# A change to a kernel

A Trainium2 kernel in raw Bass. Each change is traced through the code before it is run; then its result is given, and at the end why.

## The inputs

The reference program's inputs, by name, type and shape:

~~~text
x: float32 [3125, 32]
src: int32 [100000]
dst: int32 [100000]
edge_attr_4: float32 [100000, 4]
L0_gnn_W1: float32 [64, 64]
L0_gnn_b1: float32 [64]
L0_gnn_W2: float32 [64, 128]
L0_gnn_b2: float32 [128]
L0_gnn_W3: float32 [128, 64]
L0_gnn_b3: float32 [64]
L0_gnn_W4: float32 [64, 32]
L0_gnn_b4: float32 [32]
L2_gnn_weight: float32 [32, 32]
L2_gnn_bias: float32 [32]
L3_gnn_Wl1: float32 [32, 256]
L3_gnn_Wr1: float32 [32, 256]
L3_gnn_att1: float32 [8, 32]
L3_gnn_b1: float32 [32]
L3_gnn_g1: float32 [32]
L3_gnn_be1: float32 [32]
L3_gnn_Wl2: float32 [32, 256]
L3_gnn_Wr2: float32 [32, 256]
L3_gnn_att2: float32 [8, 32]
L3_gnn_b2: float32 [32]
L3_gnn_g2: float32 [32]
L3_gnn_be2: float32 [32]
L3_gnn_Wl3: float32 [32, 256]
L3_gnn_Wr3: float32 [32, 256]
L3_gnn_att3: float32 [8, 32]
L3_gnn_b3: float32 [32]
L3_gnn_g3: float32 [32]
L3_gnn_be3: float32 [32]
~~~

## The kernel

This version passes the check below. Parts that the changes do not touch are left out, as marked.

~~~python
from contextlib import ExitStack
import numpy as np
import concourse.bass as bass
from concourse import mybir
ALU = mybir.AluOpType
ACT = mybir.ActivationFunctionType
AX = mybir.AxisListType
F32 = mybir.dt.float32
BF16 = mybir.dt.bfloat16
I32 = mybir.dt.int32
F16 = mybir.dt.float16
P = 128
# ... lines 13 to 20 left out
SLOTS = 2 * STEPS
G = SLOTS // 8
# ... lines 23 to 26 left out
H = 8
HC = H * C
LAYERS = 3
PIECES = 16
PIECE = 4
CHUNK = PIECES * PIECE
CHUNKS = SLOTS // CHUNK
Q = SLOTS // PIECES
LAG = 10
# ... lines 36 to 46 left out
ZC = HC + H
HK = C + 1
PC = H * HK
NT = -(-(W * P) // 512)
YT = -(-2 * W // 4)
assert G % 4 == 0 and SLOTS % CHUNK == 0 and Q % 4 == 0 and G == 8 * CHUNKS
def build(nc, x, edge_blocks, L0, W_gcn, b_gcn, gat, out):
    with ExitStack() as ctx:
        def sb(name, shape, dt=F32):
            return ctx.enter_context(nc.sbuf_tensor(name, shape, dt))
        def sem(name):
            return ctx.enter_context(nc.semaphore(name))
        ps = ctx.enter_context(nc.psum_tensor("ps", [P, 8, 512], F32))
# ... lines 60 to 63 left out
        X = sb("X", [P, W, C])
# ... lines 65 to 83 left out
        xT = sb("xT", [P, 2, 512])
        ident = sb("ident", [P, P])
        identb = sb("identb", [P, P], BF16)
        iota = sb("iota", [P, P])
        ones = sb("ones", [P, P])
        w1 = sb("w1", [P, P])
        w2 = sb("w2", [P, 2, P])
        w3 = sb("w3", [P, HID])
        w4 = sb("w4", [HID, C])
        bcol = sb("bcol", [P, 2])
        b3row = sb("b3row", [P, HID])
        b4row = sb("b4row", [P, C])
        wg = sb("wg", [C, C])
        bgrow = sb("bgrow", [P, C])
        wcat = [sb(f"wcat{l}", [P, 2, ZC]) for l in range(LAYERS)]
# ... lines 99 to 105 stand in the diff
        zeros = sb("zeros", [P, P], BF16)
        lself = sb("lself", [P, W, H])
        bn = sb("bn", [P, 3, C])
        ahead = sb("ahead", [1, 2, H, PIECES + 1])
        behind = sb("behind", [1, 2, H, PIECES + 1])
        state = sb("state", [1, 2, H, PIECES + 1])
        staterow = sb("staterow", [1, 2, P])
        carrycol = sb("carrycol", [P, 2])
        anyF = sb("anyF", [P, CHUNKS])
        anyR = sb("anyR", [P, CHUNKS])
        firsts = sb("firsts", [1, 2, CHUNKS])
        first_hot = sb("first_hot", [P, CHUNKS])
        first_old = sb("first_old", [P, CHUNKS])
# ... lines 119 to 129 left out
        powers = [nodecol[:, 2, :], nodecol[:, 4, :], nodecol[:, 2, :], nodecol[:, 7, :], nodecol[:, 2, :]] \
            + [bn[:, 1, :]] * LAYERS + [nodecol[:, 2, :]]
# ... lines 132 to 159 left out
        sltmp = xT[:, :, :].rearrange("p a b -> p (a b)")[:, 0:SLOTS]
# ... lines 161 to 178 left out
        prodself = o0[:, 0:W * HC].rearrange("p (w c) -> p w c", w=W)
# ... lines 180 to 185 left out
        rz = o2[:, 0:2048].rearrange("p (k c) -> p k c", k=4)
        xs = o2[:, 2048:2048 + 2 * CHUNK * HK].rearrange("p (a n j c) -> p a n j c", a=2, n=8, j=8)
        endmax = o0[:, 512:1024]
        ysum = o2[:, 0:W * HC].rearrange("p (w k) -> p w k", w=W)
        yself = o1[:, 0:W * HC].rearrange("p (w k) -> p w k", w=W)
        yT = o0
        XT, Z, LG, PB, AG, MISC = 0, 1, 3, 4, 5, 7
        x_in, x_zeroed, zeros_made = sem("x_in"), sem("x_zeroed"), sem("zeros_made")
        exp_asked, exp_done = sem("exp_asked"), sem("exp_done")
        weights_in, weights_zeroed = sem("weights_in"), sem("weights_zeroed")
# ... lines 196 to 204 left out
        slots_copied = sem("slots_copied")
        flags_spread = sem("flags_spread")
        flags_turned = sem("flags_turned")
        flags_copied = sem("flags_copied")
        table_ready = sem("table_ready")
        table_stored = sem("table_stored")
        idx_made = sem("idx_made")
        gathered = [sem(f"gathered{b}") for b in range(2)]
        hot_made, hotb_made = sem("hot_made"), sem("hotb_made")
        hot_stored = [sem(f"hot_stored{b}") for b in range(2)]
        hot_in = [sem(f"hot_in{q}") for q in range(2)]
        firsts_made, firsts_spread = sem("firsts_made"), sem("firsts_spread")
        att_spread = sem("att_spread")
        halves_in = [sem(f"halves_in{b}") for b in range(2)]
        x_made, xt_ready, xs_kept = sem("x_made"), sem("xt_ready"), sem("xs_kept")
        rz_made, l_summed, lg_copied = sem("rz_made"), sem("l_summed"), sem("lg_copied")
        heads_made, tails_turned = sem("heads_made"), sem("tails_turned")
        carry_made, cols_turned = sem("carry_made"), sem("cols_turned")
        d_made, lasts_made, e_made = sem("d_made"), sem("lasts_made"), sem("e_made")
        weight_made, fall_made, fdiag_made = sem("weight_made"), sem("fall_made"), sem("fdiag_made")
        weight_turned, lasts_turned, endmax_copied = sem("weight_turned"), sem("lasts_turned"), sem("endmax_copied")
        fall_spread, self_added = sem("fall_spread"), sem("self_added")
        pm_made, att_summed, att_added = sem("pm_made"), sem("att_summed"), sem("att_added")
        hot_turned = sem("hot_turned")
        turned_made = sem("turned_made")
        turned_stored = [sem(f"turned_stored{b}") for b in range(2)]
        turned_in = [sem(f"turned_in{b}") for b in range(2)]
        xwin_in = [sem(f"xwin_in{b}") for b in range(2)]
        xd_summed = sem("xd_summed")
        x_turned = sem("x_turned")
        xT_copied = sem("xT_copied")
        h1_summed, h1_made = sem("h1_summed"), sem("h1_made")
# ... lines 237 to 249 left out
        z_summed = sem("z_summed")
# ... lines 251 to 279 left out
        n_gat = {3 + l: l for l in range(LAYERS)}
# ... lines 281 to 308 left out
        def _(pool):
# ... lines 310 to 327 left out
            for l in range(LAYERS):
# ... lines 329 to 354 left out
        def sp_attention(sp, l):
# ... lines 356 to 377 left out
            for u in range(G + LAG):
                if u + 2 < G:
                    rows_for(u + 2)
                if 0 <= u + 2 - LAG < G:
                    hot_for(u + 2 - LAG)
# ... lines 383 to 398 left out
        def _(sp):
# ... lines 400 to 406 left out
            sp.dma_start(X[:, 0:W - 1, :], x[0:(W - 1) * P, :].rearrange("(w p) c -> p w c", p=P)).then_inc(x_in, 16)
            sp.dma_start(X[0:LAST, W - 1, :], x[(W - 1) * P:N, :]).then_inc(x_in, 16)
# ... lines 409 to 419 left out
            for l in range(LAYERS):
                store_table(sp, 3 + l)
                sp_attention(sp, l)
            sp.wait_ge(table_ready, 4 + LAYERS)
            sp.dma_start(out[0:(W - 1) * P, :].rearrange("(w p) c -> p w c", p=P), X[:, 0:W - 1, :]).then_inc(out_stored, 16)
            sp.dma_start(out[(W - 1) * P:N, :], X[0:LAST, W - 1, :]).then_inc(out_stored, 16)
            sp.wait_ge(out_stored, 32)
        weights = [
            (w1[0:C, 0:HID], L0[0][C:2 * C, :]), (w1[2 * C:3 * C, HID:P], L0[0][C:2 * C, :]),
            (w1[C:2 * C, 0:HID], L0[0][0:C, :]), (w1[3 * C:4 * C, HID:P], L0[0][0:C, :]),
            (w1less[C:2 * C, :], L0[0][C:2 * C, :]), (w1less[3 * C:4 * C, :], L0[0][C:2 * C, :]),
            (w2[0:HID, 0, :], L0[2]), (w2[HID:P, 1, :], L0[2]), (w3[:, :], L0[4]), (w4[:, :], L0[6]),
# ... lines 432 to 437 left out
        for l, (Wl, Wr, att, bias, gamma, beta) in enumerate(gat):
            flat = att.rearrange("h c -> (h c)")
            weights += [(wcat[l][k * C:(k + 1) * C, k // 2, 0:HC], (Wl, Wr)[k % 2]) for k in range(4)]
            weights += [(attblk[l][hh * C:(hh + 1) * C, t, 3 * H + 4 * t + hh:3 * H + 4 * t + hh + 1],
                         att[4 * t + hh, :].rearrange("(p a) -> p a", a=1))
                        for t in range(2) for hh in range(4)]
            weights += [(wsum[l][:, 0:HC], Wr), (attrow[l][:, :], flat.partition_broadcast(P))]
# ... lines 445 to 447 left out
        def act_pass0(act):
# ... lines 449 to 454 left out
            def front2(i, b):
                act.wait_ge(x_turned, 2 * i + b + 3)
                act.activation(xT[:, b, :], ps[:, 3, :], ACT.Copy).then_inc(xT_copied, 1)
# ... lines 458 to 464 left out
            def back(i, b):
                g = 2 * i + b
                act.wait_ge(h1_summed, g + 1)
                act.activation(h1, ps[:, 4, :], ACT.Relu, bias=bcol[:, 0:1]).then_inc(h1_made, 1)
            def back2(i, b):
                g = 2 * i + b
                act.wait_ge(h2_summed, g + 1)
                act.activation(h2, ps[:, 5:7, :].rearrange("p k c -> p (k c)"), ACT.Relu, bias=bcol[:, 1:2]
# ... lines 473 to 475 left out
                    back(*k)
                    back2(*k)
                if f:
                    front2(*f)
                    widen(*f, behind is not None)
                if ahead:
                    front(*ahead)
            pipelined_by_three(act, steps)
        def act_attention(act, l):
            def keep(g):
                act.wait_ge(gathered[g % 2], 128 * ((1 + l) * HALF + g // 2 + 1))
                act.activation(xs[:, (g // 8) % 2, g % 8, :, 0:C], rows[:, g % 2, :, 0:C], ACT.Copy).then_inc(xs_kept, 1)
# ... lines 488 to 499 stand in the diff
                    act.wait_ge(att_summed, 4 * (l * G + k - 1))
                to = px[k % 2].rearrange("p (a j) c -> p a j c", a=2)
                act.activation(to[:, :, :, PC:PC + H],
                               endmax.rearrange("p (j a r) -> p a j r", j=4, a=2)[:, :, :, H * n:H * n + H],
                               ACT.Copy).then_inc(pm_made, 1)
            keep(0)
            turn(0)
            for u in range(G + LAG):
                phase, done = u % 8, u // 8 - 1
                if phase == 0 and 0 <= done < CHUNKS:
                    act.wait_ge(l_summed, 4 * (l * G + 8 * done + 8))
                    act.activation(lg, ps[:, LG, :], ACT.Copy).then_inc(lg_copied, 1)
                if phase == 2 and 0 <= done < CHUNKS:
                    act.wait_ge(lasts_turned, l * CHUNKS + done + 1)
# ... lines 514 to 526 stand in the diff
                    act.wait_ge(e_made, l * CHUNKS + done + 1)
                    act.activation(fall[:, :], fall[:, :], ACT.Exp).then_inc(fall_made, 1)
                if u + 1 < G:
                    keep(u + 1)
                    turn(u + 1)
        def act_degree(act):
            for g in range(G):
                b = g % 2
                if g >= 2:
                    act.wait_ge(degree_step, g - 1)
                for j in range(8):
                    last_ = act.activation(srchot[:, b, j, 0:P], iota[:, :], ACT.Abs, bias=src_b[:, 8 * g + j:8 * g + j + 1])
                last_.then_inc(src_abs, 1)
                act.wait_ge(src_abs, g + 1)
                act.activation(srchot[:, b, :, 0:P], srchot[:, b, :, 0:P], ACT.Relu, bias=ones[:, 0:1], scale=-1.0
                               ).then_inc(src_hot, 1)
        def act_small(act, n, rows_, to):
            act.wait_ge(small_turned, n + 1)
            for k in range(NT):
                c = min(512, W * P - 512 * k)
                act.activation(to[0:rows_, 512 * k:512 * k + c], ps[0:rows_, k, 0:c], ACT.Copy
                               ).then_inc(small_copied, 1)
        def act_root(act, n):
            act.wait_ge(root_asked, n + 1)
# ... lines 551 to 557 stand in the diff
                act.wait_ge(flags_turned, n + 1)
                tile = (newF, newR)[n // (Q // 4)]
                k = n % (Q // 4)
                act.activation(tile[:, 4 * k:4 * k + 4, :].rearrange("p g e -> p (g e)"), ps[:, n % 8, :], ACT.Copy
                               ).then_inc(flags_copied, 1)
            act_pass0(act)
            act_small(act, 0, HID, nodeT)
            for n in range(2):
                act_root(act, n)
            act_degree(act)
            for n in range(2, 4):
                act_root(act, n)
            act_small(act, 1, C, nodeT)
            act_root(act, 4)
            for l in range(LAYERS):
# ... lines 573 to 581 left out
            act_root(act, 5 + LAYERS)
# ... lines 583 to 598 left out
        def pe_pass0(pe):
# ... lines 600 to 612 left out
            def back_a(i, b):
                g = 2 * i + b
                pe.wait_ge(xT_copied, g + 1)
                pe.matmul(ps[:, 4, :], w1[:, :], xT[:, b, :], start=True, stop=True).then_inc(h1_summed, 1)
            def back_b(i, b):
                pe.wait_ge(h1_made, 2 * i + b + 1)
                for q in range(2):
                    mm = pe.matmul(ps[:, 5 + q, :], w2[:, q, :], h1, start=True, stop=True)
# ... lines 621 to 642 left out
        def pe_convolution(pe, pas):
            base, dbase = (pas - 1) * NP, (pas - 1) * ND
            def read(i):
# ... lines 646 to 650 left out
                for j in range(2):
                    at = (2 * (i % 4) + j) * P
                    for k in range(FOLD):
                        n = len(range(k, W, FOLD)) * C
                        for s in range(3):
                            mm = pe.matmul(ps[:, GB + i % 2, 224 * j:224 * j + n], bt[b][:, k, at:at + P],
                                           tabparts[:, k::FOLD, (2 + s) * C:(3 + s) * C],
                                           start=(k == 0 and s == 0), stop=(k == FOLD - 1 and s == 2),
                                           skip_group_check=True)
# ... lines 660 to 683 left out
            def degree(g):
                pe.wait_ge(src_hot, g + 1)
                pe.wait_ge(grp_hot, g + 1)
                for j in range(8):
                    mm = pe.matmul(ps[:, DEG, 0:W], srchot[:, g % 2, j, 0:P], srchot[:, g % 2, j, P:P + W],
                                   start=False, stop=False, skip_group_check=True)
                mm.then_inc(degree_step, 1)
            pe.wait_ge(table_ready, pas + 1)
            if pas == 1:
                pe.wait_ge(zeros_made, 1)
                pe.wait_ge(grp_hot, 1)
                pe.matmul(ps[:, DEG, 0:W], zeros[:, 0:P], zeros[:, 0:W], start=True, stop=False, skip_group_check=True)
# ... lines 696 to 707 left out
            if pas == 1:
                pe.matmul(ps[:, DEG, 0:W], zeros[:, 0:P], zeros[:, 0:W], start=False, stop=True,
                          skip_group_check=True).then_inc(degree_summed, 1)
        def pe_attention(pe, l):
            def rows_in(g):
# ... lines 713 to 717 left out
                for j in range(4):
                    for s in range(3):
                        for side in range(2):
                            q, at = 64 * side, 4 * side + j
                            m1 = pe.matmul(ps[q:q + C, XT, j * P:(j + 1) * P],
                                           rowparts[b][:, at, 2 * C + s * C:2 * C + (s + 1) * C], identb[:, :],
                                           start=(s == 0), stop=(s == 2))
                            m2 = pe.matmul(ps[q + C:q + 2 * C, XT, j * P:(j + 1) * P],
                                           xwin[:, b, 2 * side + j // 2, s * C:(s + 1) * C],
                                           turned[:, b, at * P:(at + 1) * P], start=(s == 0), stop=(s == 2))
                            if j == 3 and s == 2:
                                m1.then_inc(x_made, 1)
# ... lines 730 to 754 stand in the diff
                    pe.wait_ge(hot_in[b], 32 * (l * HALF + k // 2 + 1))
                    pe.wait_ge(pm_made, l * G + k + 1)
                pe.wait_ge(px_made, 2 * (l * G + k) + side + 1)
                pe.wait_ge(att_added, 4 * (l * G + k) + 2 * side)
                for i in range(2):
                    for j in range(2):
                        mm = pe.matmul(ps[:, AG + i, 0:PC + H], hot[:, b, 4 * side + 2 * i + j, :],
                                       px[b][:, 4 * side + 2 * i + j, :], start=(j == 0), stop=(j == 1))
                    mm.then_inc(att_summed, 1)
            pe.wait_ge(zn_read, (l + 1) * W)
            rows_in(0)
            for u in range(G + LAG):
                phase, done, k = u % 8, u // 8 - 1, u - LAG
                at = l * CHUNKS + done
                ends = 0 <= done < CHUNKS
                if u < G:
                    z_half(u, 0)
                if 0 <= k < G:
                    sums_half(k, 0)
                if phase == 2 and ends and done > 0:
                    pe.wait_ge(fdiag_made, at + 1)
# ... lines 776 to 782 stand in the diff
                    rows_in(u + 1)
                if phase == 0 and ends:
                    pe.wait_ge(heads_made, at + 1)
                    for m, col in enumerate((upto[:, 511:512], anyF[:, done:done + 1], most_[:, 0:1],
                                             anyR[:, done:done + 1])):
                        pe.transpose(ps[0:1, MISC, m * P:(m + 1) * P], col, ident[:, :]).then_inc(tails_turned, 1)
                if phase == 1 and ends:
                    pe.wait_ge(weight_made, at + 1)
                    if at > 0:
                        pe.wait_ge(px_made, 2 * (l * G + 8 * done))
                    for m in range(4):
                        mm = pe.transpose(ps[:, PB, m * P:(m + 1) * P], weight[:, m * P:(m + 1) * P], ident[:, :])
# ... lines 795 to 820 left out
        def pe_self_sums(pe, l):
            for w in range(W):
                if w >= 8:
                    pe.wait_ge(zn_read, l * W + w - 7)
                pe.matmul(ps[:, w % 8, 0:ZC], nodeC[0:C, w * P:(w + 1) * P], wsum[l][:, :],
# ... lines 826 to 846 left out
        def _(pe):
# ... lines 848 to 878 left out
            pe.matmul(ps[:, 2, 0:2 * CHUNKS], ones[0:1, :], firsts[:, :, :].rearrange("p a b -> p (a b)"),
# ... lines 880 to 882 left out
            for l in range(LAYERS):
                pe_small(pe, 2 + l, X, C, None, nodeC)
# ... lines 885 to 889 left out
        def down(ap, k):
            return ap.unsqueeze(1).broadcast_to([ap.shape[0], k, ap.shape[1]])
        @block.vector
        def _(v):
            chain = [0]
            def link(ins):
                chain[0] += 1
                ins.then_inc(linked, 1)
                v.wait_ge(linked, chain[0])
            def tt(o, a, b, op):
                link(v.tensor_tensor(o, a, b, op))
            def ts(o, a, s1, s2, op0, op1=ALU.bypass):
                link(v.tensor_scalar(o, a, s1, s2, op0, op1))
            def stt(o, a, s_, b, op0, op1):
                link(v.scalar_tensor_tensor(o, a, s_, b, op0, op1))
            def cp(o, a):
                link(v.tensor_copy(o, a))
            asked = [0]
            def rsqrt():
# ... lines 909 to 913 left out
                link(v.reciprocal(r_, r_))
                tt(t_, x_, r_, ALU.mult)
                tt(t_, t_, r_, ALU.mult)
                ts(t_, t_, -0.5, 1.5, ALU.mult, ALU.add)
                tt(x_, r_, t_, ALU.mult)
            def layernorm(of):
                mean, var = nodecol[:, 1, :], nodecol[:, 2, :]
                link(v.tensor_reduce(mean, of, AX.X, ALU.add))
                ts(mean, mean, 1.0 / C, None, ALU.mult)
                tt(T2[:, :, :], of, wide(mean, C), ALU.subtract)
                tt(rest[:, :, :], T2[:, :, :], T2[:, :, :], ALU.mult)
                link(v.tensor_reduce(var, rest[:, :, :], AX.X, ALU.add))
                ts(var, var, 1.0 / C, EPS, ALU.mult, ALU.add)
                rsqrt()
                tt(X[:, :, :], T2[:, :, :], wide(var, C), ALU.mult)
            def give_table(of):
                hi, mid, lo = (tabparts[:, :, (2 + k) * C:(3 + k) * C] for k in range(3))
                cp(tab[:, :, 0:C], of)
                cp(hi, of)
                tt(T2[:, :, :], of, hi, ALU.subtract)
                cp(mid, T2[:, :, :])
                tt(T2[:, :, :], T2[:, :, :], mid, ALU.subtract)
                cp(lo, T2[:, :, :])
# ... lines 937 to 939 left out
                        (slice(16, W), ps[:, 0, 0:(W - 16) * C].rearrange("p (w c) -> p w c", c=C))]
            def make_hot(i, b, to, made, line=iota[:, :]):
                v.tensor_tensor(to[:, b, :, :], wide(dloc[:, bass.ds(16 * i + 8 * b, 8)], P),
                                down(line, 8), ALU.is_equal).then_inc(made, 1)
            def add_steps(pas, i, b, banks, cols, between=()):
                g = pas * G + 2 * i + b
                code = v.value_load(packed[0:1, bass.ds(2 * i + b, 1)], min_val=0, max_val=(1 << 20) - 1)
                windows = [window_of(v, code, k) for k in range(4)]
                v.wait_ge(agg_summed, g + 1)
                for k, w in enumerate(windows):
                    at = acc[:, bass.ds(w, 1), 0:cols].rearrange("p a c -> p (a c)")
                    v.wait_ge(acc_added, 4 * g + k + 1)
# ... lines 952 to 958 stand in the diff
            v.memset(zeros[:, :], 0.0).then_inc(zeros_made, 1)
            v.wait_ge(edges_in, 32)
            v.wait_ge(x_zeroed, 2)
            cp(dst_all, dst_i)
            for w in range(1, W):
                link(v.tensor_scalar(junk, dst_all, float(P * w), 0.0, ALU.is_lt, ALU.add, accum_out=win[:, 0, w:w + 1]))
            v.sem_inc(counts_made, 1)
            before, blk0, blk1, steps, some = (win[:, k, :] for k in range(1, 6))
            ends, starts, shift, incr = (win[:, k, :] for k in range(6, 10))
            link(v.memset(before[:, 0:1], 0.0))
            link(v.memset(before[:, W:W + 1], float(E)))
            v.wait_ge(counts_summed, 1)
            cp(before[:, 1:W], ps[:, 0, 0:W - 1])
            cp(win_i[:, 0, :], before)
            ts(win_i[:, 0, :], win_i[:, 0, :], 8, None, ALU.arith_shift_right)
            cp(blk0, win_i[:, 0, :])
            ts(win_i[:, 1, :], before, float(BLOCK - 1), None, ALU.add)
            ts(win_i[:, 1, :], win_i[:, 1, :], 8, None, ALU.arith_shift_right)
            cp(blk1, win_i[:, 1, :])
# ... lines 978 to 981 left out
            link(v.tensor_tensor_scan(ends[:, 0:W], ones[:, 0:W], steps[:, 0:W], 0.0, ALU.mult, ALU.add))
            link(v.memset(starts[:, 0:1], 0.0))
            cp(starts[:, 1:W + 1], ends[:, 0:W])
            tt(shift, blk0, starts, ALU.subtract)
            tt(incr[:, 0:W], shift[:, 1:W + 1], shift[:, 0:W], ALU.subtract)
            link(v.memset(step_win, 0.0))
            cp(step_blk, step_no)
            for w in range(W):
                ts(step_tmp, step_no, ends[:, w:w + 1], None, ALU.is_ge)
                tt(step_win, step_win, step_tmp, ALU.add)
                stt(step_blk, step_tmp, incr[:, w:w + 1], step_blk, ALU.mult, ALU.add)
            ts(step_blk, step_blk, float(BLOCKS - 1), 0.0, ALU.min, ALU.max)
            cp(block_no[:, :], step_blk[:, STEPS:STEPS + 4])
            v.sem_inc(steps_made, 1)
            ts(step_tmp, step_win, float(W - 1), None, ALU.min)
            quad = step_tmp[0:1, 0:STEPS].rearrange("p (g k) -> p g k", k=4)
            code = win[0:1, :, :].rearrange("p a b -> p (a b)")[:, 0:G]
            stt(code, quad[:, :, 3], 32.0, quad[:, :, 2], ALU.mult, ALU.add)
            stt(code, code, 32.0, quad[:, :, 1], ALU.mult, ALU.add)
            stt(code, code, 32.0, quad[:, :, 0], ALU.mult, ALU.add)
            cp(packed[:, :], code)
            pairs = step_tmp[0:1, 0:STEPS].rearrange("p (c a n k) -> p c a n k", c=CHUNKS, a=2, n=8)
            code = code.rearrange("p (c n) -> p c n", n=8)
            stt(code, pairs[:, :, 1, :, 1], 32.0, pairs[:, :, 1, :, 0], ALU.mult, ALU.add)
            stt(code, code, 32.0, pairs[:, :, 0, :, 1], ALU.mult, ALU.add)
            stt(code, code, 32.0, pairs[:, :, 0, :, 0], ALU.mult, ALU.add)
            cp(packed2[:, :].rearrange("p (c n) -> p c n", n=8), code)
            v.wait_ge(blocks_in, 64)
            for g in range(4):
                cp(blocks_f[:, g, :], blocks_i[:, g, :])
            v.sem_inc(blocks_floated, 1)
            for g in range(4):
                ts(r_int, blocks_i[:, g, 0:BLOCK], SPAN - 1, None, ALU.bitwise_and)
                cp(r_half[:, g, :], r_int)
            v.sem_inc(r_made, 1)
            for g in range(4):
                ns = min(P, STEPS - P * g)
                for r, to in enumerate((src, dstf, prevf, nextf)):
                    v.wait_ge(slots_turned, 2 * g + r // 2 + 1)
                    for hf in range(2):
                        k = (r % 2) * 2 + hf
                        cp(to.rearrange("p (s f) -> p s f", f=2)[:, P * g:P * g + ns, hf],
                           ps[:, 2 * g + r // 2, k * P:k * P + ns])
            stt(dloc[:, :].rearrange("p (s f) -> p s f", f=2), wide(step_win[:, 0:STEPS], 2), -float(P),
                dstf.rearrange("p (s f) -> p s f", f=2), ALU.mult, ALU.add)
            ts(sltmp, dloc[:, :], 0.0, None, ALU.is_ge)
            stt(valid, dloc[:, :], float(P - 1), sltmp, ALU.is_le, ALU.mult)
            ts(gone, valid, 1.0, BIG, ALU.subtract, ALU.mult)
            tt(prevf, dstf, prevf, ALU.not_equal)
            tt(last, dstf, nextf, ALU.not_equal)
            for flag, to in ((prevf, spreads[0]), (last, spreads[1])):
                of = flag.rearrange("p (c r q) -> p c q r", c=CHUNKS, r=PIECES)
                to = to.rearrange("p (c q) r h -> p c q r h", c=CHUNKS)
                for q in range(PIECE):
                    ts(to[:, :, q, :, :], of[:, :, q, :].unsqueeze(3).broadcast_to([P, CHUNKS, PIECES, H]), -BIG, None,
                       ALU.mult)
            v.sem_inc(flags_spread, 1)
            cp(idx[:, :], src)
            v.sem_inc(idx_made, 1)
            slint = sltmp.bitcast(I32)
            cp(slint, src)
            ts(slint, slint, 7, None, ALU.arith_shift_right)
            cp(src_a, slint)
            stt(src_b, src_a, float(P), src, ALU.mult, ALU.subtract)
            tt(src_a, src_a, gone, ALU.add)
            cp(slint, src)
            ts(slint, slint, 9, None, ALU.arith_shift_right)
            cp(grp, slint)
            for k in range(FOLD):
                ts(lanes[:, k:k + 1], lane[:, 0:1], float(P * k), None, ALU.add)
            v.wait_ge(weights_in, 16 * len(weights))
            for q in (1, 3):
                at = w1[q * C:(q + 1) * C, (q // 2) * HID:(q // 2 + 1) * HID]
# ... lines 1055 to 1062 stand in the diff
            v.wait_ge(table_stored, 16)
            v.wait_ge(flags_copied, 2 * Q // 4)
            link(v.memset(acc[:, :, 0:HID + 1], 0.0))
            link(v.memset(h3[:, :, HID:HID + 1], 1.0))
            def bias0(i, b):
                g = 2 * i + b
                v.wait_ge(h3_summed, g + 1)
                v.tensor_tensor(h3[:, :, 0:HID], ps[:, 7, :].rearrange("p (j c) -> p j c", j=8),
                                down(b3row[:, :], 8), ALU.add).then_inc(h3_biased, 1)
                v.wait_ge(h3_biased, g + 1)
                v.tensor_scalar(h3[:, :, 0:HID], h3[:, :, 0:HID], 0.0, None, ALU.max).then_inc(h3_made, 1)
            def steps0(ahead, f, k, behind):
                if ahead:
# ... lines 1076 to 1091 left out
            cp(count, acc[:, :, HID])
            ts(most, count, 1.0, None, ALU.max)
            link(v.reciprocal(inv, most))
            cp(rs, most)
            ts(empty[:, :], count, 0.0, -BIG, ALU.is_equal, ALU.mult)
            v.wait_ge(small_summed, 1)
            tt(T1[:, :, :], wide(count, C), down(b4row[:, :], W), ALU.mult)
# ... lines 1099 to 1101 left out
            tt(T1[:, :, :], T1[:, :, :], X[:, :, :], ALU.add)
            layernorm(T1[:, :, :])
            rsqrt()
            ts(dis, count, 0.0, None, ALU.is_gt)
            tt(dis, dis, rs, ALU.mult)
            summed = acc[:, :, GROUPS * C:(GROUPS + 1) * C]
            def gcn(pas):
                base, dbase = (pas - 1) * NP, (pas - 1) * ND
                link(v.memset(acc[:, :, 0:GROUPS * C], 0.0))
                cp(ps[:, IOTA, 0:P], iota[:, :])
# ... lines 1112 to 1120 left out
                def stationary(d, k):
# ... lines 1122 to 1124 left out
                    if k == 0:
# ... lines 1126 to 1130 left out
                        link(v.tensor_tensor(gmask[:, b, :, :], wide(grp[:, 8 * g:8 * g + 8], GROUPS),
                                             down(iota[:, 0:GROUPS], 8), ALU.is_equal))
# ... lines 1133 to 1146 left out
                def plain_one_hot(p_):
# ... lines 1148 to 1150 left out
                    v.tensor_tensor(hotb[:, at % 2, :, :], wide(dloc[:, 8 * g:8 * g + 8], P), down(ps[:, IOTA, 0:P], 8),
# ... lines 1152 to 1158 left out
                def degree_groups(g):
                    if g >= 2:
                        v.wait_ge(degree_step, g - 1)
                    v.tensor_tensor(srchot[:, g % 2, :, P:P + W], wide(src_a[:, 8 * g:8 * g + 8], W),
                                    down(ps[:, IOTA, 0:W], 8), ALU.is_equal).then_inc(grp_hot, 1)
# ... lines 1164 to 1173 left out
                        pick(i)
                        if i > 0:
                            add_dense(i - 1)
                    else:
                        plain_one_hot(i + 1)
                        add_plain(i)
                    while pas == 1 and counted < G and (counted - 2) * len(ITEMS) < (n + 1) * G:
                        degree_groups(counted)
                        counted += 1
                add_dense(NS - 1)
                v.wait_ge(*order[0])
                link(v.tensor_reduce(summed, acc[:, :, 0:GROUPS * C].rearrange("p w (k c) -> p w c k", k=GROUPS), AX.X, ALU.add))
# ... lines 1186 to 1199 stand in the diff
                ts(attrow[l][:, :], attrow[l][:, :], 0.8, None, ALU.mult)
            gcn(1)
            tt(T1[:, :, :], summed, wide(dis, C), ALU.mult)
            tt(T1[:, :, :], T1[:, :, :], X[:, :, :], ALU.add)
            layernorm(T1[:, :, :])
            v.wait_ge(degree_summed, 1)
            ts(out_rs, ps[:, 7, 0:W], 1.0, None, ALU.max)
            rsqrt()
            tt(T1[:, :, :], X[:, :, :], wide(out_rs, C), ALU.mult)
            give_table(T1[:, :, :])
            v.wait_ge(flags_copied, 2 * Q // 4)
            for f, to in ((newF, anyF), (newR, anyR)):
                link(v.tensor_reduce(to[:, :], f[:, :, :].rearrange("p (c q) e -> p c (q e)", c=CHUNKS), AX.X, ALU.min))
            cp(firsts[:, 0, :], dloc[0:1, :].rearrange("p (c s) -> p c s", c=CHUNKS)[:, :, 0])
            ts(firsts[:, 1, :], newF[0:1, :, :].rearrange("p (c q) e -> p c (q e)", c=CHUNKS)[:, :, 0], -1.0, None,
# ... lines 1215 to 1217 left out
            ts(first_hot[:, :], ps[:, 2, 0:CHUNKS], lane[:, 0:1], None, ALU.is_equal)
            cp(first_old[:, :], ps[:, 2, CHUNKS:2 * CHUNKS])
            for k, t in enumerate((ahead, behind)):
                link(v.memset(t[:, :, :, :], -BIG))
            gcn(2)
            tt(T1[:, :, :], summed, wide(rs, C), ALU.mult)
            v.sem_inc(small_asked, 1)
            v.wait_ge(small_summed, 2)
            for w, o in out_parts():
                tt(T2[:, w, :], o, down(bgrow[:, :], w.stop - w.start), ALU.add)
            stt(T1[:, :, :], T2[:, :, :], 0.0, X[:, :, :], ALU.max, ALU.add)
            layernorm(T1[:, :, :])
            cp(X0[:, :, :], X[:, :, :])
            def attention(l):
# ... lines 1232 to 1237 stand in the diff
                        v.wait_ge(weight_turned, l * CHUNKS + k // 8 + 1)
                    v.wait_ge(xs_kept, l * G + k + 1)
                    to = px[k % 2][:, 4 * side:4 * side + 4, 0:PC].rearrange("p j (h k) -> p j h k", k=HK)
                    at = ps[:, PB, :].rearrange("p (j a r) -> p a j r", j=4, a=2)[:, side, :, H * n:H * n + H]
                    v.tensor_tensor(to, at.unsqueeze(3).broadcast_to([P, 4, H, HK]),
                                    xs[:, (k // 8) % 2, n, 4 * side:4 * side + 4, :].unsqueeze(2).broadcast_to([P, 4, H, HK]),
                                    ALU.mult).then_inc(px_made, 1)
                def add(k, side, windows):
                    for i in range(2):
                        m = 4 * (l * G + k) + 2 * side + i
                        at = acc[:, bass.ds(windows[2 * side + i], 1), 0:PC + H].rearrange("p a c -> p (a c)")
                        v.wait_ge(att_summed, m + 1)
# ... lines 1250 to 1258 left out
                def exchange(c):
                    at = l * CHUNKS + c
                    v.wait_ge(tails_turned, 4 * at + 4)
                    got = ps[0:1, MISC, :].rearrange("p (s k r h) -> p s k h r", s=2, k=2, r=PIECES)
                    cp(ahead[:, :, :, 1:PIECES + 1], got[:, 0, :, :, :])
                    cp(behind[:, :, :, 0:PIECES], got[:, 1, :, :, :])
                    lines = [t.rearrange("p h r -> p (h r)") for t in (ahead[:, 0, :, :], ahead[:, 1, :, :],
                                                                       behind[:, 0, :, :], behind[:, 1, :, :],
                                                                       state[:, 0, :, :], state[:, 1, :, :])]
                    link(v.tensor_tensor_scan(lines[4], lines[1], lines[0], -BIG, ALU.add, ALU.max))
                    link(v.tensor_tensor_scan(lines[5][:, ::-1], lines[3][:, ::-1], lines[2][:, ::-1], -BIG, ALU.add, ALU.max))
                    rows_ = staterow[:, :, :].rearrange("p k (r h) -> p k h r", h=H)
                    cp(rows_[:, 0, :, :], state[:, 0, :, 0:PIECES])
                    cp(rows_[:, 1, :, :], state[:, 1, :, 1:PIECES + 1])
                    if c < CHUNKS - 1:
                        cp(ahead[:, 0, :, 0:1], state[:, 0, :, PIECES:PIECES + 1])
# ... lines 1275 to 1285 stand in the diff
                    v.scalar_tensor_tensor(lasts, newR[:, 4 * c:4 * c + 4, :].rearrange("p q e -> p (q e)"), -1.0, most_,
                                           ALU.is_lt, ALU.mult).then_inc(lasts_made, 1)
                    tt(fall[:, :], carrycol[0:H, 0:1], most_[0:H, 0:1], ALU.subtract)
                    v.tensor_scalar(fall[:, :], fall[:, :], 0.0, first_old[0:H, c:c + 1], ALU.min, ALU.mult).then_inc(e_made, 1)
                for u in range(8, G + LAG):
# ... lines 1291 to 1297 stand in the diff
                    windows = found(k) if 0 <= k < G else None
                    if phase == 2 and ends and c > 0:
                        at = acc[:, bass.ds(windows[0], 1), 0:PC].rearrange("p a (h k) -> p (a h) k", k=HK)
                        v.wait_ge(att_added, 4 * (l * G + k))
                        link(v.tensor_tensor(at, at, fscale[:, :].unsqueeze(2).broadcast_to([P, H, HK]), ALU.mult))
# ... lines 1303 to 1308 stand in the diff
                        if windows:
# ... lines 1310 to 1321 stand in the diff
                        weigh(k + 1, 0)
                        if windows:
                            add(k, 1, windows)
                        weigh(k + 1, 1)
# ... lines 1326 to 1335 stand in the diff
                give_table(X[:, :, :])
                v.sem_inc(small_asked, 1)
                for w in range(W):
                    v.wait_ge(zn_summed, l * W + w + 1)
                    stt(prodself[:, w, :], ps[:, w % 8, 0:HC], 0.0, attrow[l][:, :], ALU.max, ALU.mult)
                    v.tensor_copy(lself[:, w, :], ps[:, w % 8, HC:ZC]).then_inc(zn_read, 1)
                selfsum = selfcol[:, 0, :, :]
                v.wait_ge(table_stored, 16 * (l + 4))
                link(v.tensor_reduce(selfsum.rearrange("p w h -> p (w h)"),
                                     prodself.rearrange("p w (h c) -> p (w h) c", h=H), AX.X, ALU.add))
                v.wait_ge(zn_read, (l + 1) * W)
                tt(lself[:, :, :], lself[:, :, :], selfsum, ALU.add)
                v.sem_inc(self_added, 1)
                link(v.memset(acc[:, :, :], 0.0))
                link(v.memset(xs[:, :, :, :, C:HK], 1.0))
# ... lines 1351 to 1362 left out
                link(v.reciprocal(m, a))
                stt(s0, m, 1.0 / H, s0, ALU.mult, ALU.mult)
                stt(s1, m, 1.0 / H, s1, ALU.mult, ALU.mult)
# ... lines 1366 to 1369 left out
                tt(z4, X[:, :, :].unsqueeze(2).broadcast_to([P, W, H, C]),
# ... lines 1371 to 1374 left out
                for w, o in out_parts():
                    tt(T1[:, w, :], o, down(brow[l][:, 0, :], w.stop - w.start), ALU.add)
                if l < LAYERS - 1:
                    stt(T1[:, :, :], T1[:, :, :], 0.01, T1[:, :, :], ALU.mult, ALU.max)
                tt(T1[:, :, :], T1[:, :, :], X[:, :, :], ALU.add)
                ts(T1[:, W - 1, :], T1[:, W - 1, :], lastmask[:, 0:1], None, ALU.mult)
                link(v.tensor_reduce(bn[:, 0, :], T1[:, :, :].rearrange("p w c -> p c w"), AX.X, ALU.add))
                v.sem_inc(bn_asked, 1)
                v.wait_ge(bn_summed, 2 * l + 1)
                ts(bn[:, 0, :], ps[:, 1, 0:C], 1.0 / N, None, ALU.mult)
                tt(T2[:, :, :], T1[:, :, :], down(bn[:, 0, :], W), ALU.subtract)
                ts(T2[:, W - 1, :], T2[:, W - 1, :], lastmask[:, 0:1], None, ALU.mult)
                tt(rest[:, :, :], T2[:, :, :], T2[:, :, :], ALU.mult)
                link(v.tensor_reduce(bn[:, 0, :], rest[:, :, :].rearrange("p w c -> p c w"), AX.X, ALU.add))
                v.sem_inc(bn_asked, 1)
                v.wait_ge(bn_summed, 2 * l + 2)
                ts(bn[:, 1, :], ps[:, 2, 0:C], 1.0 / N, EPS, ALU.mult, ALU.add)
                rsqrt()
                tt(bn[:, 2, :], bn[:, 1, :], brow[l][:, 1, :], ALU.mult)
                tt(T2[:, :, :], T2[:, :, :], down(bn[:, 2, :], W), ALU.mult)
                tt(X[:, :, :], T2[:, :, :], down(brow[l][:, 2, :], W), ALU.add)
            tt(T1[:, :, :], X[:, :, :], X0[:, :, :], ALU.add)
            layernorm(T1[:, :, :])
            v.sem_inc(table_ready, 1)
def kernel(**inputs):
# ... lines 1400 to 1419 left out
    gat = [[given(f"{k}{l}", inputs[f"L3_gnn_{k}{l}"]) for k in ("Wl", "Wr", "att", "b", "g", "be")]
           for l in range(1, LAYERS + 1)]
# ... lines 1422 to 1425 left out
~~~

## The check

Each version is built for the chip and then run in the instruction-level simulator with its race detector on. The run must end, and the outputs must be finite and agree with the reference within bounds. A version can fail by a data race, a semaphore race, a deadlock, NaN or inf, wrong values, a read of memory that it has not written, or a refusal by the build. The simulator fills memory that was never written with NaN and refuses most reads of bytes that still belong to an earlier tile.

## Change 1, to the kernel above

~~~diff
--- before.py
+++ after.py
@@ -99,7 +99,6 @@
         wsum = [sb(f"wsum{l}", [C, ZC]) for l in range(LAYERS)]
         wstk = [sb(f"wstk{l}", [P, 2, C]) for l in range(LAYERS)]
         attblk = [sb(f"attblk{l}", [P, 2, 7 * H]) for l in range(LAYERS)]
-        linblk = [sb(f"linblk{l}", [P, 7 * H + P]) for l in range(LAYERS)]
         attrow = [sb(f"attrow{l}", [P, HC]) for l in range(LAYERS)]
         brow = [sb(f"brow{l}", [P, 3, C]) for l in range(LAYERS)]
         w1less = sb("w1less", [P, HID])
@@ -488,12 +487,6 @@
             def turn(g):
                 act.wait_ge(x_made, 4 * (l * G + g + 1))
                 act.activation(xT[:, g % 2, :], ps[:, XT, :], ACT.Copy).then_inc(xt_ready, 1)
-            def leaky(g, t):
-                act.wait_ge(z_summed, 4 * (l * G + g) + 2 * t + 2)
-                if l * G + g > 0:
-                    act.wait_ge(l_summed, 4 * (l * G + g) + 2 * t - 2)
-                for side in range(2):
-                    act.activation(rz[:, 2 * t + side, :], ps[:, Z + side, :], ACT.Relu).then_inc(rz_made, 1)
             def weights_of(k):
                 n = k % 8
                 if k >= 2:
@@ -514,13 +507,9 @@
                     act.activation(endmax, ps[:, MISC, :], ACT.Copy).then_inc(endmax_copied, 1)
                     act.wait_ge(endmax_copied, l * CHUNKS + done + 1)
                     weights_of(8 * done)
-                if u < G:
-                    leaky(u, 0)
                 k = u + 1 - LAG
                 if 0 <= k < G and k % 8 != 0:
                     weights_of(k)
-                if u < G:
-                    leaky(u, 1)
                 if phase == 1 and 0 <= done < CHUNKS:
                     act.wait_ge(d_made, l * CHUNKS + done + 1)
                     act.activation(weight, weight, ACT.Exp).then_inc(weight_made, 1)
@@ -551,7 +540,7 @@
             act.activation(root[:, 0:powers[n].shape[1]], powers[n], ACT.Sqrt).then_inc(root_done, 1)
         @block.scalar
         def _(act):
-            act.wait_ge(weights_zeroed, 2 + 3 * LAYERS)
+            act.wait_ge(weights_zeroed, 2 + 2 * LAYERS)
             for dst, srcw in weights:
                 act.dma_start(dst, srcw).then_inc(weights_in, 16)
             for n in range(2 * Q // 4):
@@ -730,25 +719,21 @@
                                 m2.then_inc(x_made, 1)
             def z_half(g, t):
                 pe.wait_ge(xt_ready, l * G + g + 1)
-                pe.wait_ge(rz_made, 4 * (l * G + g) + 2 * t)
+                pe.wait_ge(rz_made, 2 * (l * G + g) + t)
                 for side in range(2):
                     q = 64 * side
                     pe.matmul(ps[:, Z + side, :], wcat[l][q:q + 64, side, t * P:(t + 1) * P], xT[q:q + 64, g % 2, :],
                               start=True, stop=True).then_inc(z_summed, 1)
-            def linear(g):
-                n = g % 8
-                if n == 0:
-                    pe.wait_ge(lg_copied, l * CHUNKS + g // 8)
-                pe.matmul(ps[:, LG, :], linblk[l][:, (7 - n) * H:(7 - n) * H + P], xT[:, g % 2, :],
-                          start=(n == 0), stop=False, skip_group_check=True)
             def logits_half(g, t):
                 n = g % 8
-                pe.wait_ge(rz_made, 4 * (l * G + g) + 2 * t + 2)
+                pe.wait_ge(rz_made, 2 * (l * G + g) + t + 1)
+                if n == 0 and t == 0:
+                    pe.wait_ge(lg_copied, l * CHUNKS + g // 8)
                 for side in range(2):
                     q = 64 * side + 32 * (n // 4)
                     p_ = (3 - n % 4) * H
                     pe.matmul(ps[q:q + 32, LG, :], attblk[l][:, t, p_:p_ + 4 * H], rz[:, 2 * t + side, :],
-                              start=False, stop=(n % 4 == 3 and t == 1), skip_group_check=True).then_inc(l_summed, 1)
+                              start=(n % 4 == 0 and t == 0), stop=(n % 4 == 3 and t == 1), skip_group_check=True).then_inc(l_summed, 1)
             def sums_half(k, side):
                 b = k % 2
                 if side == 0:
@@ -776,7 +761,6 @@
                     pe.wait_ge(endmax_copied, at + 1)
                     pe.matmul(ps[:, MISC, 0:H], ones[0:H, :], fdiag[:, :], start=True, stop=True).then_inc(fall_spread, 1)
                 if u < G:
-                    linear(u)
                     z_half(u, 1)
                     logits_half(u, 0)
                 if u + 1 < G:
@@ -952,7 +936,7 @@
                     v.tensor_tensor(at, at, banks[k], ALU.add).then_inc(acc_added, 1)
                     if k < len(between):
                         between[k]()
-            for t in [w1[:, :], w2[:, :, :]] + [w[:, :, :] for w in wcat] + [w[:, :, :] for w in attblk] + [w[:, :] for w in linblk]:
+            for t in [w1[:, :], w2[:, :, :]] + [w[:, :, :] for w in wcat] + [w[:, :, :] for w in attblk]:
                 v.memset(t, 0.0).then_inc(weights_zeroed, 1)
             v.memset(dst_i[:, (BLOCKS // P) * BLOCK:], NO_NODE).then_inc(x_zeroed, 1)
             v.memset(X[:, W - 1, :], 0.0).then_inc(x_zeroed, 1)
@@ -1055,8 +1039,6 @@
                 tt(at, at, w1less[q * C:(q + 1) * C, :], ALU.subtract)
             ts(lastmask[:, :], lastmask[:, :], float(LAST), None, ALU.is_lt)
             cp(identb[:, :], ident[:, :])
-            for l in range(LAYERS):
-                ts(attblk[l][:, :, 3 * H:4 * H], attblk[l][:, :, 3 * H:4 * H], 0.8, None, ALU.mult)
             v.sem_inc(weights_made, 1)
             v.wait_ge(x_in, 32)
             give_table(X[:, :, :])
@@ -1186,14 +1168,8 @@
             tt(T1[:, :, :], X[:, :, :], wide(dis, C), ALU.mult)
             give_table(T1[:, :, :])
             T2f = T2[:, :, :].rearrange("p w c -> p (w c)")
-            tmp2 = T2f[:, 0:2 * HC].rearrange("p (k c) -> p k c", k=2)
             tmp = T2f[0:C, 2 * HC:3 * HC]
             for l in range(LAYERS):
-                stt(tmp2, wcat[l][:, :, 0:HC], 0.2, down(attrow[l][:, :], 2), ALU.mult, ALU.mult)
-                for k in range(2):
-                    link(v.tensor_reduce(wcat[l][:, k, HC:ZC], tmp2[:, k, :].rearrange("p (h c) -> p h c", h=H),
-                                         AX.X, ALU.add))
-                    cp(linblk[l][:, 7 * H + 64 * k:8 * H + 64 * k], wcat[l][:, k, HC:ZC])
                 tt(wsum[l][:, 0:HC], wsum[l][:, 0:HC], wcat[l][0:C, 0, 0:HC], ALU.add)
                 stt(tmp, wsum[l][:, 0:HC], 0.2, attrow[l][0:C, :], ALU.mult, ALU.mult)
                 link(v.tensor_reduce(wsum[l][:, HC:ZC], tmp.rearrange("p (h c) -> p h c", h=H), AX.X, ALU.add))
@@ -1232,6 +1208,15 @@
                 def found(k):
                     code = v.value_load(packed2[0:1, k:k + 1], min_val=0, max_val=(1 << 20) - 1)
                     return [window_of(v, code, i) for i in range(4)]
+                def leaky(g, t):
+                    if g >= G:
+                        return
+                    v.wait_ge(z_summed, 4 * (l * G + g) + 2 * t + 2)
+                    if l * G + g > 0:
+                        v.wait_ge(l_summed, 4 * (l * G + g) + 2 * t - 2)
+                    z = ps[:, Z:Z + 2, :].rearrange("p k c -> p (k c)")
+                    v.scalar_tensor_tensor(rz[:, 2 * t:2 * t + 2, :].rearrange("p k c -> p (k c)"), z, 0.2, z,
+                                           ALU.mult, ALU.max).then_inc(rz_made, 1)
                 def weigh(k, side):
                     n = k % 8
                     if n == 0:
@@ -1275,11 +1260,12 @@
                     else:
                         link(v.memset(ahead[:, 0, :, 0:1], -BIG))
                     v.sem_inc(carry_made, 1)
-                def settle(c):
+                def settle(c, u):
                     at = l * CHUNKS + c
                     v.wait_ge(cols_turned, 2 * at + 2)
                     cp(carrycol[:, :], ps[:, MISC, 0:2])
                     link(scan_ahead(c, carrycol[:, 0:1]))
+                    leaky(u, 0)
                     link(scan_back(c, carrycol[:, 1:2]))
                     v.tensor_tensor(weight, lg, most_, ALU.subtract).then_inc(d_made, 1)
                     v.wait_ge(lasts_turned, at)
@@ -1291,7 +1277,7 @@
                     phase, c, k = u % 8, u // 8 - 1, u - LAG
                     ends = 0 <= c < CHUNKS
                     if phase == 1 and ends:
-                        settle(c)
+                        settle(c, u)
                     if phase == 2 and ends and c > 0:
                         v.wait_ge(fall_spread, l * (CHUNKS - 1) + c)
                         ts(fscale[:, :], ps[:, MISC, 0:H], first_hot[:, c:c + 1], 1.0, ALU.mult, ALU.add)
@@ -1303,6 +1289,7 @@
                     if phase == 0 and ends:
                         if k + 1 >= 0 and k + 1 < G:
                             weigh(k + 1, 0)
+                        leaky(u, 0)
                         v.wait_ge(lg_copied, l * CHUNKS + c + 1)
                         link(scan_ahead(c, -BIG))
                         scan_back(c, -BIG).then_inc(heads_made, 1)
@@ -1310,12 +1297,14 @@
                             add(k, 0, windows)
                         if 0 <= k + 1 < G:
                             weigh(k + 1, 1)
+                        leaky(u, 1)
                         exchange(c)
                         if windows:
                             add(k, 1, windows)
                     elif phase == 1 and ends:
                         if windows:
                             add(k, 0, windows)
+                        leaky(u, 1)
                         v.wait_ge(fall_made, l * CHUNKS + c + 1)
                         v.scalar_tensor_tensor(fdiag[:, :], ident[0:H, 0:H], fall[:, 0:1], ident[0:H, 0:H],
                                                ALU.mult, ALU.subtract).then_inc(fdiag_made, 1)
@@ -1326,10 +1315,12 @@
                     else:
                         if 0 <= k + 1 < G:
                             weigh(k + 1, 0)
+                        leaky(u, 0)
+                        if 0 <= k + 1 < G:
+                            weigh(k + 1, 1)
                         if windows:
                             add(k, 0, windows)
-                        if 0 <= k + 1 < G:
-                            weigh(k + 1, 1)
+                        leaky(u, 1)
                         if windows:
                             add(k, 1, windows)
             for l in range(LAYERS):
~~~

### Trace

1. Hunks in order.
- The `linblk` tiles go (SBUF, three of them).
- The ScalarE `leaky` goes: it read `ps[:, Z + side, :]`, wrote `rz`, waited on `z_summed` and `l_summed`, and incremented `rz_made` four times per g.
- Its two calls in the ScalarE loop go.
- The ScalarE wait on `weights_zeroed` changes from `2 + 3 * LAYERS` to `2 + 2 * LAYERS`.
- PE: the `rz_made` thresholds are halved, `linear` is removed, the `lg_copied` wait moves into `logits_half`, and the start flag for bank LG becomes `n % 4 == 0 and t == 0`.
- The call `linear(u)` goes.
- The memset list loses `linblk`.
- The 0.8 scaling of `attblk` goes.
- The building of `wcat[..HC:ZC]` and `linblk`, and `tmp2`, go.
- VectorE gains `leaky`: it reads banks Z and Z+1, writes two `rz` rows and makes one `rz_made` increment.
- `settle(c, u)` gains `leaky(u, 0)`.
- The VectorE loop gains `leaky` calls in its phase 0, phase 1 and other branches; in the last, `weigh(k + 1, 1)` moves ahead of `add(k, 0)`.

2. `weights_zeroed`. The new list is `w1`, `w2`, three `wcat` and three `attblk`, so 8 increments. The wait is 2 + 2*3 = 8. ScalarE starts its weight DMAs after all eight memsets. The count is met exactly.

3. Removed tables. `linblk` was read only by `linear` in the printed lines, and both are gone. `wcat[l][:, :, HC:ZC]` is no longer filled with sums, but `z_half` reads only `t * P:(t + 1) * P` with t in 0 and 1, which stays inside HC given 4 heads per half. `tmp` is still defined and used. Whether a left-out line names `linblk` cannot be seen.

4. Logits algebra. Before, the sum was 0.2*z through `linear` plus 0.8*relu(z). Now `rz` is meant to hold max(0.2z, z), so dropping both the 0.8 scaling and `linear` is consistent. `attrow` keeps its 0.8 factor for the self term, which still uses `wsum` with 0.2. That agrees.

5. Start flags in LG. For side 0, n = 0..3 writes partitions 0..31 and n = 4..7 writes 32..63; side 1 uses 64..95 and 96..127. Each group is one 32-partition quadrant. The PSUM page of the Trainium skill states that `first_mm` clears the bank over the quadrants written only. The start at n = 0 clears quadrants 0 and 2, and the start at n = 4 clears 1 and 3, so no open group is erased. The `lg_copied` wait at n = 0, t = 0 comes before the first overwrite. For n = 4 the same PE queue has already passed that wait. This is sound.

6. Counts for `rz_made`. One increment per (g, t) gives 2 per g. `z_half(g, t)` waits for 2*(l*G+g)+t, meaning the earlier contents of banks Z and Z+1 have been read; `logits_half(g, t)` waits for one more. For l=0, g=0: `z_half(0,0)` needs 0, `z_half(0,1)` needs 1, `logits_half(0,0)` needs 1, `logits_half(0,1)` needs 2. The thresholds agree with the producer, provided the producer runs for every g from 0.

7. Does the producer run for every g? On ScalarE the calls sat under `for u in range(G + LAG):`, so u = 0 gave `leaky(0, 0)`. The new calls sit in the VectorE loop, whose header is printed as `for u in range(8, G + LAG):`. The hunk there begins on the next line, `phase, c, k = u % 8, u // 8 - 1, u - LAG`, and leaves the header alone. The first trip is therefore u = 8. Could a left-out line in `attention` call `leaky` for g = 0..7? Left-out lines are unchanged by the diff, and VectorE had no `leaky` before. Each added call passes `u`, either directly or through `settle(c, u)`. So g = 0..7 never gets a `leaky`.

8. First trips, l = 0. PE at u = 0: `z_half(0, 0)` waits for `xt_ready` 1 and `rz_made` 0, and issues two matmuls, so `z_summed` reaches 2. `sums_half` is skipped because k = -10. Next `z_half(0, 1)` waits for `rz_made` >= 1. VectorE enters at u = 8: phase 0, c = 0, `ends` true, k = -2. `settle` is skipped, `windows` is None, and `weigh` is skipped because k + 1 = -1. `leaky(8, 0)` waits for `z_summed` >= 4*8 + 0 + 2 = 34. PE stands at 2 and cannot issue another matmul. VectorE cannot increment `rz_made` before `z_summed` is 34. No printed line on another engine increments `rz_made` now that the ScalarE function is gone.

9. Could ScalarE break the circle? Its u = 0 trip has no `leaky`. It runs `keep(1)` and then `turn(1)`, where `x_made` must reach 8. PE makes those increments in `rows_in(1)`, which comes after the blocked `z_half(0, 1)`. ScalarE stops as well. SP only feeds rows. The circle is closed on every schedule.

10. The new operands. `v.scalar_tensor_tensor(rz..., z, 0.2, z, ALU.mult, ALU.max)` has both tensor inputs in PSUM, banks Z and Z+1. The PSUM page states that a VectorE instruction may take at most one tensor input from PSUM, and that with two the second reads as zeros with no error. On silicon this would turn max(0.2z, z) into max(0.2z, 0). Does the builder refuse it? The skill describes a silent result on the chip and mentions no refusal, so this is a possible earlier stop but not a shown one. As a value fault it would come after the first `leaky`, which never executes.

11. Remaining order. In the last branch, `weigh(k+1, 1)` before `add(k, 0)` writes `px[(k+1) % 2]` while `add(k, 0)` uses AG banks, so the buffers differ. In `settle`, `leaky(u, 0)` falls between two linked scans and touches only `rz` and banks Z and Z+1, with its own `l_summed` wait guarding `rz`. Neither is reached before the stop in step 8.

12. Weighing. The certain fault is the loop starting at 8: PE waits for `rz_made` 1 and VectorE waits for `z_summed` 34, in the first attention layer. The two PSUM inputs are a second fault, which would count first only if the build rejected them, and no printed line shows such a rejection. The forecast is a hang at the start of layer 0's attention.

Verdict before the run: it deadlocks (chance of passing: 3 in 100).

### Result

The version was refused by the build.

~~~text
AssertionError: scalar_tensor_tensor: in0 and in1 cannot both be in PSUM; an instruction reads at most one non-scalar input from PSUM (copy one to SBUF first)
  line 876, in build: @block.vector
  line 1342, in _: attention(l)
  line 1292, in attention: leaky(u, 0)
  line 1218, in leaky: v.scalar_tensor_tensor(rz[:, 2 * t:2 * t + 2, :].rearrange("p k c -> p (k c)"), z, 0.2, z,
~~~

## Trying a fix

Step 10 found this fault: the builder refuses in0 and in1 of `scalar_tensor_tensor` (line 1218) because both are `z`, in PSUM; line 1292 reaches it. One operand must come from SBUF. The slots missing in steps 7 and 8 need mending too: the loop must start at 0.

~~~diff
--- before.py
+++ after.py
@@ -1216,6 +1216,7 @@
                         v.wait_ge(l_summed, 4 * (l * G + g) + 2 * t - 2)
                     z = ps[:, Z:Z + 2, :].rearrange("p k c -> p (k c)")
-                    v.scalar_tensor_tensor(rz[:, 2 * t:2 * t + 2, :].rearrange("p k c -> p (k c)"), z, 0.2, z,
-                                           ALU.mult, ALU.max).then_inc(rz_made, 1)
+                    to = rz[:, 2 * t:2 * t + 2, :].rearrange("p k c -> p (k c)")
+                    ts(to, z, 0.2, None, ALU.mult)
+                    v.tensor_tensor(to, z, to, ALU.max).then_inc(rz_made, 1)
                 def weigh(k, side):
                     n = k % 8
@@ -1274,5 +1275,5 @@
                     tt(fall[:, :], carrycol[0:H, 0:1], most_[0:H, 0:1], ALU.subtract)
                     v.tensor_scalar(fall[:, :], fall[:, :], 0.0, first_old[0:H, c:c + 1], ALU.min, ALU.mult).then_inc(e_made, 1)
-                for u in range(8, G + LAG):
+                for u in range(G + LAG):
                     phase, c, k = u % 8, u // 8 - 1, u - LAG
                     ends = 0 <= c < CHUNKS
~~~

Each VectorE instruction now reads one PSUM tensor, and `ts` waits on `linked` before the maximum reads `rz`. `rz_made` still rises twice per g, after both reads of the Z banks. Trips 0 to 7 have `ends` false and k negative, so they run only `leaky`, which feeds PE from g = 0. The remaining risk is an ordering that ScalarE's removed waits supplied, or a wait in left-out PE lines; neither shows in the printed order. Chance of passing: 83 in 100.

The patched version passed the check.

The run confirms that both edits together pass, though the patched version was not run on a chip. No run tested the operand edit alone, with the loop still starting at 8, so the deadlock rests on the trace's count. The patch cures the operand fault, and its `linked` wait is needed, because the maximum reads what `ts` wrote. It gives up the single fused instruction for each call of `leaky`.

## Why change 1 failed

The rule is that a VectorE instruction may take at most one tensor input from PSUM. The assertion is the builder's, and the PSUM page of the Trainium skill states the same limit. Before the change ScalarE's `ACT.Relu` read one PSUM tensor at a time, and `linear` supplied the 0.2z part through PE.

The second fault has its own rule: a threshold that counts from g = 0 needs a producer that runs from g = 0. ScalarE's loop over `range(G + LAG)` had supplied that.

The trace in hindsight. Step 10 quoted the right instruction and the right limit, then let it go: "a possible earlier stop but not a shown one". It took the skill's account of a silent second read of zeros as a reason not to count on a stop at the build. The check as printed lists a refusal by the build among the failures, and both inputs carry the one name `z`, a slice of `ps`. Step 12 therefore ranked a running fault above an operand fault.

The hang of steps 7 to 9 is a second fault that the printed lines support. No run showed it: the failing version was never built, and the patched version mends both places at once. The counts of steps 2 and 6 hold.

To carry over. When a change moves a step to VectorE as a two-tensor instruction, check the memory of each tensor input: two from PSUM break the stated limit and this builder refuses them. Rank such an operand fault ahead of a hang in the run, which needs a built program.
